# A change to a kernel

A Trainium2 kernel in raw Bass. Each change is traced through the code before it is run; then its result is given, and at the end why.

## The inputs

From the reference program:

~~~python
kernel_name = 'mk_lm_tower_d1_tok_ids1024_r4_bc5884'
~~~

The reference program's inputs, by name, type and shape:

~~~text
x: int32 [128, 128]
L0_tok_weights: float32 [1026, 256]
L0_attn_in_proj_weight: float32 [768, 256]
L0_attn_in_proj_bias: float32 [768]
L0_attn_out_proj_weight: float32 [256, 256]
L0_attn_out_proj_bias: float32 [256]
L0_ffn_router_w: float32 [256, 8]
L0_ffn_w_gate: float32 [8, 256, 128]
L0_ffn_w_up: float32 [8, 256, 128]
L0_ffn_w_down: float32 [8, 128, 256]
L0_ffn_ws_gate: float32 [256, 256]
L0_ffn_ws_up: float32 [256, 256]
L0_ffn_ws_down: float32 [256, 256]
~~~

## The kernel

This version passes the check below. Parts that the changes do not touch are left out, as marked.

~~~python
from contextlib import ExitStack
import concourse.bass as bass
from concourse import mybir
import numpy as np
ALU = mybir.AluOpType
ACT = mybir.ActivationFunctionType
AX = mybir.AxisListType
F32 = mybir.dt.float32
F32R = mybir.dt.float32r
BF16 = mybir.dt.bfloat16
I32 = mybir.dt.int32
U32 = mybir.dt.uint32
P = 128
NB = 128
D = 256
K = D // P
H = 16
HD = D // H
SLOT = 32
QUADS = H // 4
E = 8
TOP = 6
FB = E + 2
PAD, SEP = 1, 4
EPS = 1e-5
SCALE = float(HD) ** -0.5
NPOS = NB + 1
def even(n):
    return n + n % 2
OFFSET = [sum(even(i + 2) for i in range(b)) for b in range(NB + 1)]
ROWS = OFFSET[NB]
CT = 3
C = CT * P
NC = ROWS // C
assert NC * C == ROWS and NC % 2 == 0
GB = 8
NG = NB // GB
WB = 6
REST = max(b for b in range(NB) if OFFSET[b] <= C * (NC - 1))
assert (NC - 2) * WB < REST <= (NC - 1) * WB and NB - REST <= WB
assert all(OFFSET[WB * (m + 1)] <= C * (m + 1) for m in range(NC - 2))
C_ID, C_TRI, C_DIAG, C_IOTA, C_COL, C_OFF, C_HEAD = 0, 128, 192, 448, 576, 704, 832
C_KEEP, C_ALL = 448, 896
W_O, W_R, W_DN, W_GU, W_ALL = 0, 512, 528, 3088, 8208
def constants():
    t = np.zeros((P, C_ALL), np.float32)
    t[:, C_ID:C_ID + P] = np.eye(P)
    i, j = np.arange(E)[:, None], np.arange(E)[None, :]
    t[:, C_TRI:C_TRI + E * E] = (j < i).reshape(-1)
    t[:H, C_DIAG:C_DIAG + D] = np.repeat(np.eye(H), HD, axis=1)
    t[:, C_IOTA:C_IOTA + P] = np.arange(1, P + 1)
    t[:, C_COL:C_COL + NB] = np.arange(NB)
    t[:, C_OFF:C_OFF + NB] = np.array(OFFSET[:NB]) - 1
    row, g, h = np.arange(P)[:, None, None], np.arange(QUADS)[None, :, None], np.arange(H)[None, None, :]
    t[:, C_HEAD:C_HEAD + QUADS * H] = (h == 4 * g + row // SLOT).reshape(P, -1)
    return t
def row_table():
    r = np.concatenate([np.minimum(np.arange(even(b + 2)), NPOS - 1) for b in range(NB)])
    r = np.concatenate([r, np.zeros(C, r.dtype)])
    return np.ascontiguousarray(r.reshape(-1, P).T.astype(np.int32))
def batches():
    out = []
    for g in range(NG):
        b = GB * g
        while b < GB * (g + 1):
            e = b + 1
            while e < GB * (g + 1) and OFFSET[e] - OFFSET[b] + P <= 512 and OFFSET[e + 1] - OFFSET[b] <= 512:
                e += 1
            out.append((g, b, e))
            b = e
    return out
BATCHES = batches()
HOT = 64
EARLY = 9
READY = sum(OFFSET[b0] < C for _, b0, _ in BATCHES)
LOW_STEPS = 6
assert all(g < EARLY for g, b0, _ in BATCHES if OFFSET[b0] < C)
def tower(nc, x, table, consts, rows_of, w_qk, w_v, b_qk, b_v, b_o, w_ffn, out):
    ctx = ExitStack()
    with ctx:
        def sb(name, shape, dt=F32):
            return ctx.enter_context(nc.sbuf_tensor(name, shape, dt))
        def sem(name):
            return ctx.enter_context(nc.semaphore(name))
        biased_dram = nc.dram_tensor("biased_rows", (NPOS, D), F32, kind="Internal").ap()
        rows_dram = nc.dram_tensor("compact_rows", (ROWS, D), F32, kind="Internal").ap()
        psum = ctx.enter_context(nc.psum_tensor("psum", [P, 8, 512], F32))
        bank = [psum[:, i, :] for i in range(8)]
        den = psum[:, 0:4, :].rearrange("p q (h b) -> p (q h) b", b=NB)
        wgu_hi = sb("wgu_hi", [P, FB * 2 * K * P], F32R)
        wgu_lo = sb("wgu_lo", [P, FB * 2 * K * P], F32R)
        wdn_hi = sb("wdn_hi", [P, FB * D], F32R)
        wdn_lo = sb("wdn_lo", [P, FB * D], F32R)
        wo_hi = sb("wo_hi", [P, K * D], F32R)
        wo_lo = sb("wo_lo", [P, K * D], F32R)
        wr = sb("wr", [P, K, 2, E], F32R)
        ctxT = sb("ctxT", [P, K, ROWS])
        keep = sb("keep", [P, C_KEEP])
        pos_row = sb("pos_row", [P, NB], U32)
        rows_sb = sb("rows_sb", [P, CT * (NC + 1)], I32)
        table_idx = sb("table_idx", [P, 2, CT], U32)
        out_idx = sb("out_idx", [P, 2, WB], U32)
        vals = sb("vals", [P, NB + D])
        small = sb("small", [P, 192])
        xT_hi = sb("xT_hi", [P, 2, K, C], F32R)
        xT_lo = sb("xT_lo", [P, 2, K, C], F32R)
        hid_hi = sb("hid_hi", [P, 4, C], F32R)
        hid_lo = sb("hid_lo", [P, 4, C], F32R)
        ctx_hi = sb("ctx_hi", [P, K, C], F32R)
        ctx_lo = sb("ctx_lo", [P, K, C], F32R)
        region = sb("region", [P, 10496])
        def part(base, at, *dims):
            n = int(np.prod(dims))
            v = base[:, at:at + n]
            if len(dims) == 1:
                return v
            names = "abcd"[:len(dims)]
            return v.rearrange(f"p ({' '.join(names)}) -> p {' '.join(names)}",
                               **{m: d for m, d in zip(names, dims)})
        ident = keep[:, C_ID:C_ID + P]
        tri = part(keep, C_TRI, E, E)
        diag = keep[0:H, C_DIAG:C_DIAG + D]
        count = vals[:, 0:NB]
        v = vals[:, NB:NB + D]
        ET = part(region, 0, H, P)
# ... lines 126 to 151 left out
        onehot = flat[:, 0:P * NB // 2].bitcast(BF16).rearrange("p (b q) -> p b q", b=NB)
        stage_at = 2 * ROWS - D - P - W_ALL
        stage = flat[:, stage_at:stage_at + W_ALL]
        hid = part(region, 0, 2, C)
        sg = part(region, 2 * C, 2, C)
# ... lines 157 to 207 left out
        et_ps, et_sb = sem("et_ps"), sem("et_sb")
        pos_ready, hot_dve, hot_pool = sem("pos_ready"), sem("hot_dve"), sem("hot_pool")
        count_ps, count_sb, den_ps = sem("count_ps"), sem("count_sb"), sem("den_ps")
        special_sb = sem("special_sb")
        more_ps, more_sb = sem("more_ps"), sem("more_sb")
        split_act, split_dve, split_pool = sem("split_act"), sem("split_dve"), sem("split_pool")
        cv_act, cv_pool = sem("cv_act"), sem("cv_pool")
        unit_ps, unit_norm, rden_ready = sem("unit_ps"), sem("unit_norm"), sem("rden_ready")
# ... lines 216 to 234 left out
        def hot_width(i):
            return min(P, even(GB * (i + 1) + 1))
        def after(eng, s, value):
            if not (isinstance(value, int) and value <= 0):
                eng.wait_ge(s, value)
        def after_alone(eng, s, value):
            after(eng, s, value)
            eng.sem_inc(passed, 1)
        def nth(c, par, each):
            return (each // 2) * (c - par)
        def first_chunk(c):
            return isinstance(c, int) and c == 0
        def front_bank(c, par, i):
            if first_chunk(c):
                return bank[(1, 2, 3, 1, 2, 3, 4)[i]]
            return bank[6 + (par + i) % 2]
        def follow(eng, s, count):
            def one(ins):
                count[0] += 1
                ins.then_inc(s, 1)
                eng.wait_ge(s, count[0])
            return one
        block = ctx.enter_context(nc.Block())
        STEPS = (NC - 2) // 2
        def all_chunks(eng, chunk):
            chunk(0, 0, first=True)
            with eng.Fori(0, STEPS) as i:
                chunk(2 * i + 1, 1)
                chunk(2 * i + 2, 0)
            chunk(NC - 1, 1, last=True)
        @block.sync
        def _(sp):
# ... lines 267 to 277 left out
            sp.dma_start(rows_sb[:, :], rows_of).then_inc(ld_rows, 16)
            sp.dma_start(stage, w_ffn).then_inc(ld_stage, 16)
            sp.wait_ge(table_biased, 2)
            sp.dma_start(biased_dram[0:P, :], t2b[:, 0, :]).then_inc(biased_stored, 16)
# ... lines 282 to 288 left out
            def store(c, par):
                for t0, t1 in ((0, 2), (2, CT)):
                    after(sp, acc_done, 15 * c + 12 + t1)
                    sp.dma_start(rows_dram[bass.ds(c * C + t0 * P, (t1 - t0) * P), :].rearrange("(t p) d -> p t d", p=P),
                                 acc[:, par, t0:t1]).then_inc(stored[t0][par], 16)
            def write_out(m, par, b0, n):
                after(sp, gathered[par], nth(m, par, 16 * WB) + 16 * n)
                sp.dma_start(out[:, bass.ds(b0, n), :], gath[:, par, 0:n, :]).then_inc(gath_free[par], 16)
            def chunk(c, par, first=False, last=False):
                if not first:
                    store(c - 1, 1 - par)
                if not first:
                    write_out(c - 1, 1 - par, (c - 1) * WB, REST - (c - 1) * WB if last else WB)
            all_chunks(sp, chunk)
            store(NC - 1, 1)
# ... lines 304 to 310 left out
        def _(pe):
# ... lines 312 to 314 left out
            xT0 = bank[0][:, 0:K * (NPOS + 1)].rearrange("p (k n) -> p k n", k=K)
            for k in range(K):
                nc.tensor.transpose(xT0[:, k, 0:P], t2n[:, 0, k * P:(k + 1) * P], ident)
                last = nc.tensor.transpose(xT0[:, k, P:P + 2], t2n[0:2, 1, k * P:(k + 1) * P], ident[0:2, 0:2])
            last.then_inc(xnT_ps, 1)
            pe.wait_ge(xnT_sb, 1)
            pe.wait_ge(ld_w, 32)
            N1 = NPOS + 1
            for i in range(2 * QUADS):
                o = bank[1 + i // 2][:, (i % 2) * N1:(i % 2 + 1) * N1]
                for k in range(K):
                    last = mm(o, w_qk_sb[:, k, i * P:(i + 1) * P], xnT[:, k, :], start=(k == 0), stop=(k == K - 1))
                if i % 2:
                    last.then_inc(qk_ps, 1)
            for k in range(K):
                mm(bank[5][:, 0:D], xnT[:, k, 0:P], w_v_sb[:, k, :], start=(k == 0), stop=(k == K - 1))
            for k in range(K):
                last = mm(bank[5][0:H, D:2 * D], xnT[:, k, P:P + 1].to_broadcast([P, H]), w_v_sb[:, k, :],
                          start=(k == 0), stop=(k == K - 1))
            last.then_inc(v_ps, 1)
            for rnd in range(2):
                pe.wait_ge(qk_sb, 8)
                if rnd == 1:
                    pe.wait_ge(v_sb, 2)
                for r in range(4):
                    for j in range(2):
                        g = 2 * rnd + j
                        last = mm(bank[4 * rnd + r][:, j * NPOS:(j + 1) * NPOS],
                                  qT[SLOT * r:SLOT * (r + 1), g, 0:P], kT[SLOT * r:SLOT * (r + 1), g, 0:NPOS],
                                  start=True, stop=True)
                    last.then_inc(score_ps, 1)
            pe.wait_ge(qd_ready, 1)
            pe.wait_ge(score_exp, 4)
            for g in range(QUADS):
                last = mm(bank[0][0:H, 0:NPOS], Qd[:, g, :], kT[:, g, 0:NPOS], start=(g == 0), stop=(g == QUADS - 1))
            last.then_inc(score_ps, 1)
            pe.wait_ge(score_exp, 8)
            for h in range(H):
                last = nc.tensor.transpose(bank[4 + h // 4][:, (h % 4) * P:(h % 4 + 1) * P], Es[:, h, 0:P], ident)
                if h % 4 == 3:
                    last.then_inc(et_ps, 1)
            nc.tensor.transpose(bank[1][0:H, 0:P], Es[:, :, P], ident).then_inc(et_ps, 1)
            pe.wait_ge(score_exp, 9)
            nc.tensor.transpose(bank[2][:, 0:H], E129[:, 0:P], ident[0:H, 0:H]).then_inc(et_ps, 1)
            pe.wait_ge(pos_ready, 1)
            pe.wait_ge(zeroed, 2)
            mm(bank[3][:, 0:NB], zero_bf.to_broadcast([P, P]), zero_bf.to_broadcast([P, NB]), start=True, stop=True)
            for b in range(NB):
                if b % GB == 0:
                    pe.wait_ge(hot_pool if b < HOT else hot_dve, (b % HOT) // GB + 1)
                w = hot_width(b // GB)
                last = mm(bank[3][0:w, b:b + 1], onehot[:, b, 0:w], ones_bf, start=True, stop=True)
            last = mm(bank[3][0:H, 256:257], is129.to_broadcast([P, H]), ones_bf, start=True, stop=True)
            last.then_inc(count_ps, 1)
            pe.wait_ge(count_sb, 2)
            pe.wait_ge(et_sb, 6)
            pe.wait_ge(special_sb, 1)
            mm(bank[4][:, 0:H], ETk, dcount, start=True, stop=True).then_inc(more_ps, 1)
            for h in range(H):
                last = mm(den[:, h, :], ET[:, h, :], count, start=True, stop=True)
            last.then_inc(den_ps, 1)
            def transposes(g):
                def step(n, b0, b1, k):
                    pe.wait_ge(unit_norm, QUADS * (g + 1))
                    after(pe, tr_out, K * n + k - 1)
                    for b in range(b0, b1):
                        o = OFFSET[b] - OFFSET[b0]
                        last = nc.tensor.transpose(bank[6 + k][:, o:o + P], ctxn[:, g % 2, b - GB * g, k * P:(k + 1) * P], ident)
                    if b1 == NB:
                        pe.wait_ge(last_sb, 1)
                        o = OFFSET[NB] - OFFSET[b0]
                        last = mm(bank[6 + k][:, o - 2:o], m129[:, k * P:(k + 1) * P], ones16, start=True, stop=True)
                    last.then_inc(tr_ps[k], 1)
                return [lambda n=n, b0=b0, b1=b1, k=k: step(n, b0, b1, k)
                        for n, (gg, b0, b1) in enumerate(BATCHES) if gg == g for k in range(K)]
            def split3(o, lhs, rhs, start, stop):
                mm(o, lhs[0], rhs[0], start=start, stop=False)
                mm(o, lhs[0], rhs[1], start=False, stop=False)
                return mm(o, lhs[1], rhs[0], start=False, stop=stop)
            def front_free(c, i):
                if first_chunk(c):
                    return
                if i == 0:
                    after(pe, xlo_done, 3 * c - 1)
                elif i == 1:
                    after(pe, r_step, c)
                elif i in (2, 3, 4):
                    after(pe, h2_done, 3 * c + i - 1)
                else:
                    after(pe, xlo_done, 3 * c + i - 4)
            def project(c, par, t):
                after(pe, ctxhi_done, c + 1)
                after(pe, ctxlo_done, c + 1)
                front_free(c, t)
                for k in range(K):
                    lhs = (ctx_hi[:, k, t * P:(t + 1) * P], ctx_lo[:, k, t * P:(t + 1) * P])
                    last = split3(front_bank(c, par, t)[:, 0:D], lhs, (wo_hi[:, k * D:(k + 1) * D], wo_lo[:, k * D:(k + 1) * D]),
                                  k == 0, k == K - 1)
                last.then_inc(proj_done, 1)
            def transpose_x(c, par, t):
                after(pe, xn_done, 3 * c + t + 1)
                front_free(c, 3 + t)
                o = front_bank(c, par, 3 + t)
                for k in range(K):
                    last = nc.tensor.transpose(o[:, k * P:(k + 1) * P], (xn_first if first_chunk(c) else xn)[:, t, k * P:(k + 1) * P], ident)
                last.then_inc(xT_ps, 1)
            def route(c, par):
                after(pe, xlo_done, 3 * (c + 1))
                front_free(c, 6)
                o = front_bank(c, par, 6)
                for t in range(CT):
                    cols = slice(t * P, (t + 1) * P)
                    for k in range(K):
                        mm(o[:, t * 16:t * 16 + 16], xT_hi[:, par, k, cols], wr[:, k, :, :].rearrange("p a e -> p (a e)"),
                           start=(k == 0), stop=False)
                    for k in range(K):
                        last = mm(o[:, t * 16:t * 16 + E], xT_lo[:, par, k, cols], wr[:, k, 0, :], start=False, stop=(k == K - 1))
                last.then_inc(router_ps, 1)
            def block_in(c, par, j, which, done, free):
                after(pe, free, 10 * c + j - 1)
                o = bank[2 * (j % 2) + which][:, 0:C]
                for k in range(K):
                    at = ((2 * j + which) * K + k) * P
                    last = split3(o, (wgu_hi[:, at:at + P], wgu_lo[:, at:at + P]), (xT_hi[:, par, k, :], xT_lo[:, par, k, :]),
                                  k == 0, k == K - 1)
                last.then_inc(done, 1)
            def gate(c, par, j):
                block_in(c, par, j, 0, gate_done, silu_done)
            def up(c, par, j):
                block_in(c, par, j, 1, up_done, hid_done)
            def down(c, par, p, t):
                after(pe, hhi_done, 10 * c + 2 * p + 2)
                after(pe, hlo_done, 10 * c + 2 * p + 2)
                after(pe, acc_done, 15 * c + 3 * p + t - 1)
                o = bank[4 + (15 * par + 3 * p + t) % 2]
                for e in range(2):
                    j = 2 * p + e
                    slot = (10 * par + j) % 4
                    lhs = (hid_hi[:, slot, t * P:(t + 1) * P], hid_lo[:, slot, t * P:(t + 1) * P])
                    rhs = (wdn_hi[:, j * D:(j + 1) * D], wdn_lo[:, j * D:(j + 1) * D])
                    if p < 4:
                        last = split3(o[:, e * D:(e + 1) * D], lhs, rhs, True, True)
                    else:
                        last = split3(o[:, 0:D], lhs, rhs, e == 0, e == 1)
                last.then_inc(down_done, 1)
            pe.wait_ge(more_sb, 1)
            for g in range(NG):
                pe.wait_ge(cv_act, g + 1)
                pe.wait_ge(cv_pool, g + 1)
                work = transposes(g - 1) if g else []
                for q in range(QUADS):
                    u = QUADS * g + q
                    after(pe, unit_norm, u - 1)
                    for i in range(4):
                        h = 4 * q + i
                        o = bank[4 + u % 2][:, i * P:(i + 1) * P].rearrange("p (b d) -> p b d", b=GB)
                        whole = g < NG - 1
                        last = mm(o, ET[:, h, :], cv[:, g % 2, :, h * HD:(h + 1) * HD], start=True, stop=whole)
                        if not whole:
                            last = mm(o[:, GB - 1, :], ETk, Vdiag[:, h * HD:(h + 1) * HD], start=False, stop=True)
                    last.then_inc(unit_ps, 1)
                    if g == NG - 1 and q < CT:
                        pe.wait_ge(rden_ready, NG)
                        pe.wait_ge(split_act, 4)
                        pe.wait_ge(split_dve, LOW_STEPS)
                        project(0, 0, q)
                    if work:
                        work.pop(0)()
                assert not work
            mm(bank[0][0:H, 0:D], ET129[:, :], cv[:, (NG - 1) % 2, GB - 1, :], start=True, stop=False)
            mm(bank[0][0:H, 0:D], Ed, cVb, start=False, stop=True)
            mm(bank[0][0:H, D:D + 1], ET129[:, :], count[:, NB - 1:NB], start=True, stop=False)
            mm(bank[0][0:H, D:D + 1], Ed, c129, start=False, stop=True).then_inc(last_ps, 1)
            for t in range(CT):
                transpose_x(0, 0, t)
            for step in transposes(NG - 1):
                step()
            route(0, 0)
            pe.wait_ge(tr_out, K * len(BATCHES))
            pe.wait_ge(split_pool, 1)
            def chunk(c, par, first=False, last=False):
                nxt, npar = c + 1, 1 - par
                after(pe, xlo_done, 3 * (c + 1))
                for p in range(5):
                    ahead = [[], [lambda: project(nxt, npar, 0), lambda: project(nxt, npar, 1)],
                             [lambda: project(nxt, npar, 2)],
                             [lambda: transpose_x(nxt, npar, 0), lambda: transpose_x(nxt, npar, 1)],
                             [lambda: transpose_x(nxt, npar, 2), lambda: route(nxt, npar)]][p]
                    def back(t):
                        if p > 0:
                            down(c, par, p - 1, t)
                        elif not first:
                            down(c - 1, npar, 4, t)
                    gate(c, par, 2 * p)
                    up(c, par, 2 * p)
                    if len(ahead) > 0 and not last:
                        ahead[0]()
                    back(0)
                    gate(c, par, 2 * p + 1)
                    back(1)
                    up(c, par, 2 * p + 1)
                    if len(ahead) > 1 and not last:
                        ahead[1]()
                    back(2)
            all_chunks(pe, chunk)
            for t in range(CT):
                down(NC - 1, 1, 4, t)
        @block.scalar
        def _(act):
            A = nc.scalar.activation
            act.wait_ge(xnT_ps, 1)
            A(xnT, bank[0][:, 0:K * (NPOS + 1)].rearrange("p (k n) -> p k n", k=K), ACT.Copy).then_inc(xnT_sb, 1)
            act.wait_ge(ld_bias, 48)
            for i in range(2 * QUADS):
                act.wait_ge(qk_ps, i // 2 + 1)
                dst = (qT if i < QUADS else kT)[:, i % QUADS, :]
                N1 = NPOS + 1
                A(dst, bank[1 + i // 2][:, (i % 2) * N1:(i % 2 + 1) * N1], ACT.Identity,
                  bias=b_qk_sb[:, i:i + 1]).then_inc(qk_sb, 1)
            for i in range(8):
                act.wait_ge(score_max, i + 1)
                for j in range(2):
                    h = 4 * (2 * (i // 4) + j) + i % 4
                    last = A(Es[:, h, :], bank[i][:, j * NPOS:(j + 1) * NPOS], ACT.Exp, bias=nmax[:, h:h + 1], scale=SCALE)
                last.then_inc(score_exp, 1)
            act.wait_ge(score_max, 9)
            A(E129, bank[0][0:H, 0:NPOS], ACT.Exp, bias=qmax, scale=SCALE).then_inc(score_exp, 1)
            A(warm, ident[:, 0:1], ACT.Silu)
            for i in range(4):
                act.wait_ge(et_ps, i + 1)
                A(ET[:, 4 * i:4 * i + 4, :].rearrange("p h q -> p (h q)"), bank[4 + i][:, :], ACT.Copy).then_inc(et_sb, 1)
            act.wait_ge(et_ps, 5)
            A(ETk, bank[1][0:H, 0:P], ACT.Copy).then_inc(et_sb, 1)
            act.wait_ge(et_ps, 6)
            A(ET129[:, :], bank[2][:, 0:H], ACT.Copy).then_inc(et_sb, 1)
            act.wait_ge(ld_stage, 16)
            A(wgu_hi[:, :], stage[:, W_GU:W_ALL], ACT.Copy).then_inc(split_act, 1)
            act.wait_ge(count_sb, 2)
            act.wait_ge(v_sb, 1)
            act.wait_ge(qk_sb, 8)
            def cv_part(g):
                after(act, unit_ps, QUADS * (g - 1))
                for i in range(5):
                    last = A(cv[:, g % 2, i, :], v, ACT.Copy, scale=count[:, GB * g + i:GB * g + i + 1])
                last.then_inc(cv_act, 1)
            act.wait_ge(score_ps, 9)
            act.wait_ge(biased_stored, 32)
            act.wait_ge(special_sb, 1)
            cv_part(0)
            cv_part(1)
            A(wo_hi[:, :], stage[:, W_O:W_R], ACT.Copy).then_inc(split_act, 1)
            A(wr[:, :, 0, :], stage[:, W_R:W_DN].rearrange("p (k e) -> p k e", k=K), ACT.Copy).then_inc(split_act, 1)
            A(wdn_hi[:, :], stage[:, W_DN:W_GU], ACT.Copy).then_inc(split_act, 1)
            def ctx_high(c):
                after(act, proj_done, 3 * c)
                A(ctx_hi[:, :, :], ctxT[:, :, bass.ds(c * C, C)], ACT.Copy).then_inc(ctxhi_done, 1)
            def columns_out(g):
                if g == 0:
                    act.wait_ge(count_ps, 1)
                    act.wait_ge(split_act, 4)
                    act.wait_ge(split_dve, 1)
                    assert stage_at + W_R >= ROWS + OFFSET[3 * GB]
                if g == 3:
                    act.wait_ge(split_dve, LOW_STEPS)
                    assert stage_at + W_GU >= ROWS + OFFSET[8 * GB]
                if g == 8:
                    act.wait_ge(split_pool, 1)
                for n, (gg, b0, b1) in enumerate(BATCHES):
                    if gg == g:
                        for k in range(K):
                            act.wait_ge(tr_ps[k], n + 1)
                            A(ctxT[:, k, OFFSET[b0]:OFFSET[b1]], bank[6 + k][:, 0:OFFSET[b1] - OFFSET[b0]], ACT.Copy).then_inc(tr_out, 1)
            for g in range(NG - 1):
                if g + 2 < NG:
                    cv_part(g + 2)
                columns_out(g)
                if g == EARLY:
                    act.wait_ge(tr_out, K * READY)
                    ctx_high(0)
            def x_high(c, par, t):
                after(act, xT_ps, 3 * c + t + 1)
                after(act, up_done, 10 * (c - 1))
                A(xT_hi[:, par, :, t * P:(t + 1) * P], front_bank(c, par, 3 + t)[:, 0:D].rearrange("p (k n) -> p k n", k=K),
                  ACT.Copy).then_inc(xhi_done, 1)
            def tanh_half(c):
                after(act, lmax_done, c + 1)
                A(logit[:, 3, :], logit[:, 2, :], ACT.Tanh, scale=0.5).then_inc(tanh_done, 1)
            def silu(c, j):
                n = 10 * c + j
                after(act, gate_done, n + 1)
                after(act, hid_done, n - 1)
                A(sg[:, j % 2, :], bank[2 * (j % 2)][:, 0:C], ACT.Silu).then_inc(silu_done, 1)
            def hid_high(c, par, j):
                after(act, hid_done, 10 * c + j + 1)
                after(act, down_done, 15 * c + 3 * ((j - 4) // 2 + 1))
                A(hid_hi[:, (10 * par + j) % 4, :], hid[:, j % 2, :], ACT.Copy).then_inc(hhi_done, 1)
            for t in range(CT):
                x_high(0, 0, t)
            columns_out(NG - 1)
            act.wait_ge(tr_out, K * len(BATCHES))
            def chunk(c, par, first=False, last=False):
                if not last:
                    ctx_high(c + 1)
                for p in range(5):
                    silu(c, 2 * p)
                    hid_high(c, par, 2 * p)
                    if p == 0:
                        tanh_half(c)
                    if p == 3 and not last:
                        x_high(c + 1, 1 - par, 0)
                    if p == 4 and not last:
                        x_high(c + 1, 1 - par, 2)
                    silu(c, 2 * p + 1)
                    hid_high(c, par, 2 * p + 1)
                    if p == 3 and not last:
                        x_high(c + 1, 1 - par, 1)
            all_chunks(act, chunk)
        @block.vector
        def _(dve):
            V = nc.vector
            link = follow(dve, dve_step, [0])
            dve.wait_ge(ld_table, 32)
            dve.wait_ge(zeroed, 2)
            for t in range(2):
                last = V.bn_stats(stats[:, t, :], t2[:, t, :])
            link(last)
            for t in range(2):
                last = V.bn_aggr(mv[:, t, :], stats[:, t, :])
            link(last)
            V.tensor_scalar(veps[:, 0:2], mv[:, 0:2, 1], EPS, None, ALU.add).then_inc(table_var, 1)
            dve.wait_ge(table_rstd, 1)
            for t in range(2):
                V.tensor_scalar(t2n[:, t, :], t2[:, t, :], mv[:, t, 0:1], rstd[:, t:t + 1],
                                ALU.subtract, ALU.mult).then_inc(table_norm, 1)
            dve.wait_ge(ld_x, 16)
            dve.wait_ge(ld_const, 32)
            Z = NB // 2
            V.scalar_tensor_tensor(scan[:, 0, 0, Z:], x_sb, float(SEP), col, ALU.is_equal, ALU.mult)
            link(V.tensor_scalar(scan[:, 0, 1, Z:], x_sb, float(PAD), None, ALU.is_equal))
            src, step = 0, 1
            while step < NB:
                link(V.tensor_tensor(scan[:, 1 - src, :, Z:], scan[:, src, :, Z:], scan[:, src, :, Z - step:Z + NB - step], ALU.max))
                src, step = 1 - src, 2 * step
            V.tensor_tensor(pos, col, scan[:, src, 0, Z:], ALU.subtract)
            link(V.tensor_scalar(valid, scan[:, src, 1, Z:], -1.0, 1.0, ALU.mult, ALU.add))
            link(V.scalar_tensor_tensor(pos, pos, 1.0, valid, ALU.add, ALU.mult))
            link(V.tensor_scalar(pos, pos, 1.0, None, ALU.add))
            V.tensor_tensor(pos_row[:, :], pos, off, ALU.add)
            V.tensor_scalar(is129, pos[:, NB - 1:NB], float(NPOS), None, ALU.is_equal).then_inc(pos_ready, 1)
            def hots(i):
                cols, w = slice(GB * i, GB * (i + 1)), hot_width(i)
                V.tensor_tensor(onehot[:, cols, 0:w], iota[:, 0:w].unsqueeze(1).to_broadcast([P, GB, w]),
                                pos[:, cols].unsqueeze(2).to_broadcast([P, GB, w]), ALU.is_equal).then_inc(hot_dve, 1)
            for i in range(2):
                hots(HOT // GB + i)
            dve.wait_ge(ld_bias, 48)
            for t in range(2):
                V.tensor_tensor(t2b[:, t, :], t2[:, t, :], b_o_sb, ALU.add).then_inc(table_biased, 1)
            dve.wait_ge(v_ps, 1)
            V.tensor_tensor(v, bank[5][:, 0:D], b_v_sb, ALU.add).then_inc(v_sb, 1)
            V.tensor_tensor(Vb, bank[5][0:H, D:2 * D], b_v_sb[0:H, :], ALU.add).then_inc(v_sb, 1)
            dve.wait_ge(qk_sb, 8)
            V.tensor_tensor(Qd, head_mask, qT[:, :, P:P + 1].to_broadcast([P, QUADS, H]), ALU.mult).then_inc(qd_ready, 1)
            for i in range(8):
                dve.wait_ge(score_ps, i + 1)
                h0 = 8 * (i // 4) + i % 4
                link(V.tensor_reduce(smax[:, h0:h0 + 5:4], bank[i][:, 0:2 * NPOS].rearrange("p (j n) -> p j n", j=2), axis=AX.X, op=ALU.max))
                V.tensor_scalar(nmax[:, h0:h0 + 5:4], smax[:, h0:h0 + 5:4], -SCALE, None, ALU.mult).then_inc(score_max, 1)
            dve.wait_ge(score_ps, 9)
            link(V.tensor_reduce(qmax, bank[0][0:H, 0:NPOS], axis=AX.X, op=ALU.max))
            V.tensor_scalar(qmax, qmax, -SCALE, None, ALU.mult).then_inc(score_max, 1)
            for i in range(2, (NB - HOT) // GB):
                hots(HOT // GB + i)
            dve.wait_ge(count_ps, 1)
            V.tensor_copy(count, bank[3][:, 0:NB]).then_inc(count_sb, 1)
            V.tensor_copy(c129, bank[3][0:H, 256:257]).then_inc(count_sb, 1)
            dve.wait_ge(count_sb, 2)
            dve.wait_ge(v_sb, 2)
            dve.wait_ge(score_exp, 9)
            V.tensor_scalar(dcount, keep[0:H, C_ID:C_ID + H], c129, None, ALU.mult)
            V.tensor_scalar(Ed, keep[0:H, C_ID:C_ID + H], E129[:, P:P + 1], None, ALU.mult)
            link(V.tensor_scalar(cVb, Vb, c129, None, ALU.mult))
            V.tensor_tensor(Vdiag, cVb, diag, ALU.mult).then_inc(special_sb, 1)
            def weights_low():
                dve.wait_ge(split_act, 4)
                V.tensor_tensor(wo_lo[:, :], stage[:, W_O:W_R], wo_hi[:, :].bitcast(F32), ALU.subtract).then_inc(split_dve, 1)
                yield
                V.tensor_tensor(wr[:, :, 1, :], stage[:, W_R:W_DN].rearrange("p (k e) -> p k e", k=K),
                                wr[:, :, 0, :].bitcast(F32), ALU.subtract).then_inc(split_dve, 1)
                n = FB * D // (LOW_STEPS - 2)
                for i in range(0, FB * D, n):
                    V.tensor_tensor(wdn_lo[:, i:i + n], stage[:, W_DN + i:W_DN + i + n],
                                    wdn_hi[:, i:i + n].bitcast(F32), ALU.subtract).then_inc(split_dve, 1)
                    yield
            low = weights_low()
            dve.wait_ge(more_ps, 1)
            V.tensor_copy(den_more, bank[4][:, 0:H]).then_inc(more_sb, 1)
            dve.wait_ge(more_sb, 1)
            def residual(c, par, t):
                after(dve, proj_done, 3 * c + t + 1)
                after(dve, emb_in[par], nth(c, par, 16 * CT) + 16 * CT)
                after(dve, stored[t][par], nth(c, par, 16))
                V.tensor_tensor(acc[:, par, t, :], front_bank(c, par, t)[:, 0:D], (emb_first if first_chunk(c) else emb[:, par])[:, t, :], ALU.add).then_inc(h2_done, 1)
                after(dve, h2_done, 3 * c + t + 1)
                V.bn_stats(stats[:, t, :], acc[:, par, t, :]).then_inc(stats_done, 1)
            def variance(c):
                after_alone(dve, stats_done, 3 * (c + 1))
                for t in range(CT):
                    last = V.bn_aggr(mv[:, t, :], stats[:, t, :])
                last.then_inc(bn_done, 1)
                after(dve, bn_done, c + 1)
                V.tensor_scalar(veps, mv[:, :, 1], EPS, None, ALU.add).then_inc(veps_done, 1)
            def normalise(c, par):
                after(dve, rstd_done, c + 1)
                after(dve, xT_ps, 3 * c)
                for t in range(CT):
                    V.tensor_scalar((xn_first if first_chunk(c) else xn)[:, t, :], acc[:, par, t, :], mv[:, t, 0:1], rstd[:, t:t + 1],
                                    ALU.subtract, ALU.mult).then_inc(xn_done, 1)
            def x_low(c, par, t):
                after(dve, xhi_done, 3 * c + t + 1)
                cols = slice(t * P, (t + 1) * P)
                V.tensor_tensor(xT_lo[:, par, :, cols], front_bank(c, par, 3 + t)[:, 0:D].rearrange("p (k n) -> p k n", k=K),
                                xT_hi[:, par, :, cols].bitcast(F32), ALU.subtract).then_inc(xlo_done, 1)
            def sums_inverse(g):
                if g == NG - 1:
                    link(V.tensor_tensor(den[:, :, NB - 1], den[:, :, NB - 1], den_more, ALU.add))
                V.reciprocal(rden[:, g % 2, :].rearrange("p (h b) -> p h b", b=GB),
                             den[:, :, GB * g:GB * (g + 1)]).then_inc(rden_ready, 1)
# ... lines 743 to 770 left out
            L = [logit[:, i, :].rearrange("p (t e) -> p t e", e=E) for i in range(6)]
            G = [cmp[:, i, :].rearrange("p (t i j) -> p t i j", i=E, j=E) for i in range(2)]
            R = 11
            def softmax_in(c, par):
                after(dve, router_ps, c + 1)
                ps = front_bank(c, par, 6)[:, 0:CT * 16].rearrange("p (t a e) -> p t a e", a=2, e=E)
                V.tensor_copy(L[0], ps[:, :, 1, :]).then_inc(r_order, 1)
                after(dve, r_order, R * c + 1)
                V.tensor_tensor(L[1], ps[:, :, 0, :], L[0], ALU.add).then_inc(r_step, 1)
                after(dve, r_step, c + 1)
                V.tensor_reduce(lmax, L[1], axis=AX.X, op=ALU.max).then_inc(r_order, 1)
                after(dve, r_order, R * c + 2)
                V.tensor_tensor(L[2], L[1], lmax.unsqueeze(2).to_broadcast([P, CT, E]), ALU.subtract).then_inc(lmax_done, 1)
            def softmax_out(c, par):
                mine = L[1].unsqueeze(3).to_broadcast([P, CT, E, E])
# ... lines 786 to 807 left out
            def hidden(c, j):
                n = 10 * c + j
                after(dve, silu_done, n + 1)
                after(dve, up_done, n + 1)
                after(dve, hhi_done, n - 1)
                after(dve, hlo_done, n - 1)
                V.tensor_tensor(hid[:, j % 2, :], bank[2 * (j % 2) + 1][:, 0:C], sg[:, j % 2, :], ALU.mult).then_inc(hid_done, 1)
            def add_experts(c, par, p, t):
                U = 3 * p + t
# ... lines 817 to 820 left out
                if p < 4:
# ... lines 822 to 826 left out
                    V.scalar_tensor_tensor(a, b[:, D:2 * D], w[:, 2 * p + 1:2 * p + 2], a, ALU.mult, ALU.add).then_inc(acc_done, 1)
                else:
                    V.tensor_tensor(a, b[:, 0:D], a, ALU.add).then_inc(acc_done, 1)
            softmax_in(0, 0)
            def chunk(c, par, first=False, last=False):
                nxt, npar = c + 1, 1 - par
                for p in range(5):
                    def back(t):
                        if p > 0:
                            add_experts(c, par, p - 1, t)
                        elif not first:
                            add_experts(c - 1, npar, 4, t)
                    hidden(c, 2 * p)
                    if p == 1 and not last:
                        residual(nxt, npar, 0)
                    if p == 2 and not last:
                        residual(nxt, npar, 2)
                        variance(nxt)
                    if p == 3 and not last:
                        x_low(nxt, npar, 0)
                    if p == 4 and not last:
                        x_low(nxt, npar, 2)
                    back(0)
                    back(1)
                    hidden(c, 2 * p + 1)
                    if p == 0:
                        softmax_out(c, par)
                    if p == 1 and not last:
                        residual(nxt, npar, 1)
                    if p == 3 and not last:
                        x_low(nxt, npar, 1)
                    if p == 4 and not last:
                        softmax_in(nxt, npar)
                    back(2)
                    if p == 2 and not last:
                        normalise(nxt, npar)
            all_chunks(dve, chunk)
            for t in range(CT):
                add_experts(NC - 1, 1, 4, t)
        @block.gpsimd
        def _(pool):
            G = nc.gpsimd
            G.memset(t2[:, 1, :], 0.0).then_inc(zeroed, 1)
            G.memset(minus_half, -0.5)
            G.memset(ones2, 1.0)
            G.memset(ones_bf, 1.0)
            G.memset(zero_bf, 0.0)
            G.memset(scan[:, :, :, 0:NB // 2], 0.0).then_inc(zeroed, 1)
            pool.wait_ge(zeroed, 2)
            pool.wait_ge(table_var, 1)
            G.tensor_tensor(rstd[:, 0:2], veps[:, 0:2], minus_half[:, 0:2], ALU.pow).then_inc(table_rstd, 1)
            pool.wait_ge(pos_ready, 1)
            for i in range(HOT // GB):
                w = hot_width(i)
                for b in range(GB * i, GB * (i + 1)):
                    last = G.tensor_scalar(onehot[:, b, 0:w], iota[:, 0:w], pos[:, b:b + 1], None, ALU.is_equal)
                last.then_inc(hot_pool, 1)
            def fetch_rows(c, par):
                def step(t):
                    if t == 0:
                        after(pool, h2_done, 3 * (c - 1))
                        G.tensor_copy(table_idx[:, par, :], rows_sb[:, bass.ds(CT * c, CT)].bitcast(U32)).then_inc(idx_done, 1)
                        after_alone(pool, idx_done, c + 1)
                    G.indirect_dma_start(out=(emb_first if first_chunk(c) else emb[:, par])[:, t, :], out_offset=None, in_=biased_dram[:, :],
                                         in_offset=bass.IndirectOffsetOnAxis(ap=table_idx[:, par, t:t + 1], axis=0)
                                         ).then_inc(emb_in[par], 16)
                return step
            def inverse_std(c):
                after(pool, veps_done, c + 1)
                G.tensor_tensor(rstd, veps, minus_half, ALU.pow).then_inc(rstd_done, 1)
            def ctx_low(c):
                after(pool, ctxhi_done, c + 1)
                G.tensor_tensor(ctx_lo[:, :, :], ctxT[:, :, bass.ds(c * C, C)], ctx_hi[:, :, :].bitcast(F32), ALU.subtract).then_inc(ctxlo_done, 1)
            pool.wait_ge(biased_stored, 32)
            pool.wait_ge(count_sb, 2)
            pool.wait_ge(v_sb, 1)
            pool.wait_ge(score_ps, 9)
            pool.wait_ge(special_sb, 1)
            for g in range(NG):
                after(pool, unit_ps, QUADS * (g - 1))
                for i in range(5, GB):
                    last = G.tensor_scalar(cv[:, g % 2, i, :], v, count[:, GB * g + i:GB * g + i + 1], None, ALU.mult)
                last.then_inc(cv_pool, 1)
                if g == 1:
                    pool.wait_ge(split_act, 1)
                    G.tensor_tensor(wgu_lo[:, :], stage[:, W_GU:W_ALL], wgu_hi[:, :].bitcast(F32), ALU.subtract).then_inc(split_pool, 1)
                if g == 2:
                    pool.wait_ge(ld_rows, 16)
                    for t in range(CT):
                        fetch_rows(0, 0)(t)
            ctx_low(0)
            inverse_std(0)
            pool.wait_ge(last_ps, 1)
            for t in range(CT):
                fetch_rows(1, 1)(t)
            pool.wait_ge(tr_out, K * len(BATCHES))
            def gather(m, par, b0, n):
                def step(i):
                    if i == 0:
                        after(pool, gath_free[par], nth(m, par, 16) + 16)
                        G.tensor_copy(out_idx[:, par, 0:n], pos_row[:, bass.ds(b0, n)]).then_inc(gidx_done, 1)
                        after_alone(pool, gidx_done, m + 1)
                    G.indirect_dma_start(out=gath[:, par, i, :], out_offset=None, in_=rows_dram[:, :],
                                         in_offset=bass.IndirectOffsetOnAxis(ap=out_idx[:, par, i:i + 1], axis=0)
                                         ).then_inc(gathered[par], 16)
                return step
            def hid_low(c, par, j):
                after(pool, hhi_done, 10 * c + j + 1)
                slot = (10 * par + j) % 4
                G.tensor_tensor(hid_lo[:, slot, :], hid[:, j % 2, :], hid_hi[:, slot, :].bitcast(F32), ALU.subtract).then_inc(hlo_done, 1)
            def chunk(c, par, first=False, last=False):
                rows = fetch_rows(c + 2, par)
                n = 0 if first else REST - (c - 1) * WB if last else WB
                result = gather(c - 1, 1 - par, (c - 1) * WB, n)
                if first:
                    ctx_low(c + 1)
                for j in range(FB):
                    hid_low(c, par, j)
                    if not last:
                        if j < CT:
                            rows(j)
                        if j == 0 and not first:
                            ctx_low(c + 1)
                        if j == 4:
                            inverse_std(c + 1)
                    if 3 <= j < 3 + n:
                        if j == 3:
                            for s in (stored_a, stored_b):
                                after(pool, s[1 - par], nth(c - 1, 1 - par, 16) + 16)
                        result(j - 3)
            all_chunks(pool, chunk)
            for par in range(2):
                pool.wait_ge(stored_a[par], 16 * (NC // 2))
                pool.wait_ge(stored_b[par], 16 * (NC // 2))
                pool.wait_ge(emb_in[par], 16 * CT * len(range(par, NC + 1, 2)))
            for i in range(NB - REST):
                gather(NC - 1, 1, REST, NB - REST)(i)
def kernel(**inputs):
# ... lines 965 to 973 left out
    def halves(w):
        return w.reshape(K, P, -1).transpose(1, 0, 2)
# ... lines 976 to 992 left out
    args = [nc.dram_tensor(f"in_{k}", w.shape, mybir.dt.from_np(w.dtype), kind="ExternalInput").ap()
            for k, w in arrays.items()]
    out = nc.dram_tensor("out", (P, NB, D), F32, kind="ExternalOutput").ap()
# ... lines 996 to 999 left out
~~~

## The check

Each version is built for the chip and then run in the instruction-level simulator with its race detector on. The run must end, and the outputs must be finite and agree with the reference within bounds. A version can fail by a data race, a semaphore race, a deadlock, NaN or inf, wrong values, a read of memory that it has not written, or a refusal by the build. The simulator fills memory that was never written with NaN and refuses most reads of bytes that still belong to an earlier tile. The race detector takes semaphore waits and drains, with what follows from them, as order. Queue order serves between TensorE's matmuls and transposes, except in the row-tile case below; on another engine it does not order a compute instruction's write after an earlier compute instruction's read, whatever the distance. It also counts as data races, when nothing orders them, two engines on one PSUM bank and 32-partition quadrant, reads included; two matmuls from different row tiles of one tiling mode into one bank and quadrant; and two Pool instructions in which different Q7 cores both read or both write the same 16 partitions, the cores being counted from each operand's start partition. A wait on an engine's compute instruction covers its earlier compute instructions. Most reads of SBUF or PSUM bytes last written under another tensor's name are refused, padding included.

## Change 1, to the kernel above

~~~diff
--- before.py
+++ after.py
@@ -70,7 +70,7 @@
             b = e
     return out
 BATCHES = batches()
-HOT = 64
+HOT = 24
 EARLY = 9
 READY = sum(OFFSET[b0] < C for _, b0, _ in BATCHES)
 LOW_STEPS = 6
@@ -491,7 +491,7 @@
                 step()
             route(0, 0)
             pe.wait_ge(tr_out, K * len(BATCHES))
-            pe.wait_ge(split_pool, 1)
+            pe.wait_ge(split_pool, 5)
             def chunk(c, par, first=False, last=False):
                 nxt, npar = c + 1, 1 - par
                 after(pe, xlo_done, 3 * (c + 1))
@@ -578,7 +578,7 @@
                     act.wait_ge(split_dve, LOW_STEPS)
                     assert stage_at + W_GU >= ROWS + OFFSET[8 * GB]
                 if g == 8:
-                    act.wait_ge(split_pool, 1)
+                    act.wait_ge(split_pool, 5)
                 for n, (gg, b0, b1) in enumerate(BATCHES):
                     if gg == g:
                         for k in range(K):
@@ -907,10 +907,13 @@
                 for i in range(5, GB):
                     last = G.tensor_scalar(cv[:, g % 2, i, :], v, count[:, GB * g + i:GB * g + i + 1], None, ALU.mult)
                 last.then_inc(cv_pool, 1)
-                if g == 1:
+                if 2 <= g < 7:
                     pool.wait_ge(split_act, 1)
-                    G.tensor_tensor(wgu_lo[:, :], stage[:, W_GU:W_ALL], wgu_hi[:, :].bitcast(F32), ALU.subtract).then_inc(split_pool, 1)
-                if g == 2:
+                    n = (W_ALL - W_GU) // 5
+                    i = n * (g - 2)
+                    G.tensor_tensor(wgu_lo[:, i:i + n], stage[:, W_GU + i:W_GU + i + n], wgu_hi[:, i:i + n].bitcast(F32),
+                                    ALU.subtract).then_inc(split_pool, 1)
+                if g == 8:
                     pool.wait_ge(ld_rows, 16)
                     for t in range(CT):
                         fetch_rows(0, 0)(t)
~~~

### Trace

1. The hunks, in order.
   - `HOT = 24` (was 64) moves the split of the `onehot` groups between Pool (`hot_pool`) and Vector (`hot_dve`). It appears in both producer loops and in PE's wait expression.
   - PE's wait before its chunk loop becomes `split_pool` 5 (was 1).
   - ScalarE's wait in `columns_out` at `g == 8` becomes `split_pool` 5 (was 1).
   - Pool's single `wgu_lo` subtraction at g == 1 becomes five slices at g = 2..6, each incrementing `split_pool`. The first `fetch_rows(0, 0)` moves from g == 2 to g == 8, touching `table_idx`, `emb_first` and `emb_in[0]`.

2. Producers after `HOT = 24`. Pool runs `for i in range(HOT // GB)`, so i = 0, 1, 2, writing columns 0..23 and taking `hot_pool` to 3. Vector runs `hots(HOT // GB + i)` for i = 0, 1, writing groups 3 and 4 (columns 24..39), `hot_dve` 1 and 2. After the score maxima it runs `for i in range(2, (NB - HOT) // GB)`: (128 - 24) // 8 = 13, so i = 2..12, groups 5..15, columns 40..127, `hot_dve` 3..13. Every column is written once, so coverage holds.

3. The consumer. PE has `pe.wait_ge(hot_pool if b < HOT else hot_dve, (b % HOT) // GB + 1)` at each b that is a multiple of 8. Does the value match the producing increment?
   - b = 0, 8, 16: `hot_pool` 1, 2, 3. Right.
   - b = 24, 32, 40: b % 24 = 0, 8, 16, so `hot_dve` 1, 2, 3. Groups 3, 4, 5 are increments 1, 2, 3. Right.
   - b = 48: 48 % 24 = 0, so `hot_dve` 1. Group 6 is written by `hots(3 + 3)`, increment 4. Wrong.
   - b = 72: 72 % 24 = 0, so value 1. Group 9 is increment 7. Wrong.
   - b = 120: 120 % 24 = 0, so value 1. Group 15 is increment 13. Wrong.
   
   With HOT = 64, b % 64 equals b - 64 for every b from 64 to 127, so the modulo was exact because 64 is half of 128. At 24 it wraps four times. The largest `hot_dve` value that PE waits for is 3.

4. Could another wait order PE's reads of columns 48..127 behind Vector? Before the one-hot matmuls PE waits for `score_exp` 8 and 9, `pos_ready` 1 and `zeroed` 2. `score_exp` 9 follows ScalarE's wait on `score_max` 9, which Vector increments on `V.tensor_scalar(qmax, qmax, -SCALE, ...)`. The loop `for i in range(2, (NB - HOT) // GB)` is issued after that line, so `score_max` 9 covers only groups 3 and 4. `hot_dve` 3 covers group 5, and a wait on an engine's instruction covers only that instruction and earlier ones. The next PE wait tied to Vector is `pe.wait_ge(count_sb, 2)`, which comes after all the `onehot` reads. Nothing closes groups 6..15.

5. The bytes. `onehot[:, b, 0:w]` for b = 48 has w = `hot_width(6)` = min(128, even(57)) = 58. Vector's `hots(6)` writes `onehot[:, 48:56, 0:58]` through the same view of `flat`, and PE reads it as the stationary operand. They are the same SBUF bytes on two engines: a write and a read that nothing orders. The fault exists even where Vector happens to be faster. Vector's groups 5..15 take 8w elements each, 400 to 1024, roughly 9 µs in all, against short PE matmuls with one output column. PE may overtake and see unwritten bytes, or may not. The unordered pair is present either way.

6. Does the `wgu_lo` split hold? W_ALL - W_GU = 8208 - 3088 = 5120 and FB·2·K·P = 10·2·2·128 = 5120. n = 1024, and g = 2, 4, 6 give i = 0, 2048, 4096, the last slice ending at 5120. `split_pool` reaches 5. All operands are in SBUF, so Pool may take them. Each slice reads `wgu_hi` behind `split_act` 1, ScalarE's copy of it.

7. Could ScalarE overwrite `stage` before the slices finish? OFFSET[64] = 2176 and ROWS = 8448. stage_at = 16896 - 384 - 8208 = 8304, so the W_GU part starts at 11392, above 8448 + 2176 = 10624. Groups below 8 therefore stay off it. From g == 8, `split_pool` 5 guards it.

8. Could that wait deadlock? Pool's slices at g = 2..6 need `unit_ps` up to QUADS·5 = 20, and PE reaches units 0..19 with g up to 4, needing `tr_out` only from early groups. `columns_out(8)` on ScalarE comes later than those. PE's `split_pool` 5 comes after all NG groups. No cycle in the printed lines.

9. The moved `fetch_rows(0, 0)`. `after(pool, h2_done, -3)` is skipped, `ld_rows` is waited on, and `biased_stored` 32 was waited on earlier. Its consumer waits `emb_in[0]` 48. Pool reaches g == 8 after `unit_ps` 28, which PE supplies without the first chunk's residual: `project(0, 0, q)` runs at g == NG - 1. The lines that place `residual(0, 0, t)` on Vector are left out, so that ordering is not settled here, but the `emb_in` wait still protects the data.

10. Ranking. The unordered accesses to `onehot` columns 48..127 come early, before the counts, and exist on every schedule. NaN, an unwritten read or wrong counts depend on timing and would be consequences of the same fault. The forecast is a data race between Vector's `hots` writes and PE's one-hot matmul reads, starting at column 48.

Verdict before the run: it fails with a data race (chance of passing: 2 in 100).

### Result

The version failed with a data race.

~~~text
RaceCondition: Single-core race (core 0)
READ(ctxT) without proper synchronization with prior op WRITE(ctxT) which is DVE instruction #49, but this READ is only synchronized with DVE instructions through #48.
Prior Instruction I-3351 : DVE TensorTensor out=[dt.bfloat16@ctxT_set+6144:[[33792, 128], [128, 8], [1, 58]]] in=[dt.float32@region_set+5140:[[10496, 128], [0, 8], [1, 58]], dt.float32@region_set+9920:[[10496, 128], [1, 8], [0, 58]]] op=AluOpType.is_equal  update:S[hot_dve]++1
Current Instruction I-300 :  PE Matmult wait:S[hot_dve]>=1 out=[dt.float32@psum_set+1584:[[4096, 58], [1, 1]]] in=[dt.bfloat16@small_set+192:[[384, 128], [1, 1]], dt.bfloat16@ctxT_set+6144:[[33792, 128], [1, 58]]] start_tensor_calc=True stop_tensor_calc=True tile_size=(128, 64) tile_position=(0, 0) 
~~~

## Trying a fix

Step 3 found this fault. DVE #49, I-3351, writes group 6 at ctxT_set+6144 (column 48), width 58. PE's I-300 reads it after `hot_dve` 1; #48 is group 5, reached by value 3. The wait must count groups from `HOT` without wrapping.

~~~diff
--- before.py
+++ after.py
@@ -362,5 +362,5 @@
             for b in range(NB):
                 if b % GB == 0:
-                    pe.wait_ge(hot_pool if b < HOT else hot_dve, (b % HOT) // GB + 1)
+                    pe.wait_ge(hot_pool if b < HOT else hot_dve, (b if b < HOT else b - HOT) // GB + 1)
                 w = hot_width(b // GB)
                 last = mm(bank[3][0:w, b:b + 1], onehot[:, b, 0:w], ones_bf, start=True, stop=True)
~~~

PE now waits for `hot_pool` 1 to 3 and `hot_dve` 1 to 13, exactly the increments of groups 0 to 15. Vector reaches 13 from score results PE has already issued, so no cycle appears. `count_ps` again follows every one-hot write, which protects the `ctxT` bytes when columns are written. The remaining risk is the moved `fetch_rows(0, 0)` and its left-out buffer views; the five slices cover 5120 columns and look sound. Chance of passing: 88 in 100.

The patched version passed the check.

The run confirms that counting groups from `HOT` closes the race, and that the moved `fetch_rows(0, 0)` and the five slices pass together with it; the patched version was not run on a chip. The patch cures the fault: it adds no wait and raises only the wait values that the reads need. It keeps every part of the change. The expression stands at one printed place, and the printed code shows no other to mend.

## Why change 1 failed

The rule comes from the code's increment order together with the Trainium skill's overview page: engines run in parallel and synchronize only through semaphores. Before the change, each wait value from b = 64 on equalled its group's `hot_dve` increment, and the columns below 64 were covered by `hot_pool`, so all these reads were protected. A chip is exposed too: PE could read `onehot` bytes before Vector writes them and spoil the counts. Whether it overtakes on a given run was not tried.

The trace in hindsight. The forecast of a data race starting at column 48 was right. Steps 3 and 4 decided it and hold: one set each wait value against its increment, the other ruled out cover from `score_max` 9 and `hot_dve` 3.

The patched version keeps the five `wgu_lo` slices, the `split_pool` 5 waits and the fetch at g == 8, so the conclusions of steps 6 to 8 stand in the simulator. Step 9 left the Vector placement of `residual(0, 0, t)` open because its lines are left out; the pass closes that doubt in the simulator only. No second fault showed.

To carry over. When a constant that splits work between two producers changes, recompute every consumer's wait value for each group against the producer's increment order. A modulo that stands in for subtracting the split point is exact only while the remaining range is no longer than the modulus.
